# A change to a kernel

A Trainium2 kernel in raw Bass. Each change is traced through the code before it is run; then its result is given, and at the end why.

## The inputs

The reference program's inputs, by name, type and shape:

~~~text
x: float32 [16, 128, 1024]
ctx_4096: float32 [16, 128, 1024]
g_xattn: float32 [1]
g_ffn: float32 [1]
L0_xattn_weight: float32 [128, 128, 3]
L0_ffn_gate_w: float32 [1024, 8]
L0_ffn_up_w: float32 [1024, 2048]
L0_ffn_down_w: float32 [2048, 1024]
L0_ffn_fc1_w: float32 [1024, 512]
L0_ffn_fc2_w: float32 [512, 1024]
L0_ffn_expert_w: float32 [512, 512]
L0_ffn_ln_gamma: float32 [1024]
L0_ffn_ln_beta: float32 [1024]
~~~

## The kernel

This version passes the check below. Parts that the changes do not touch are left out, as marked.

~~~python
from contextlib import ExitStack
import concourse.bass as bass
from concourse import mybir
ALU = mybir.AluOpType
ACT = mybir.ActivationFunctionType
AX = mybir.AxisListType
F32 = mybir.dt.float32
F16 = mybir.dt.float16
BF16 = mybir.dt.bfloat16
I32 = mybir.dt.int32
RMAX = bass.bass_isa.ReduceOp.max
RADD = bass.bass_isa.ReduceOp.add
P = 128
# ... lines 14 to 19 left out
WX, WG, WF1, WUP, W2E, WDN = range(6)
LO, HI = 0, 1
def flamingo_block(nc, x, ctx, g_xattn, g_ffn, w_xattn, w_gate, w_up, w_down, w_fc1, w_fc2,
                   w_expert, ln_gamma, ln_beta, out):
    B, C, T = x.shape
    INT = w_up.shape[1]
    LAT = w_fc1.shape[1]
    NE = w_gate.shape[1]
    KB = T // P
    IT = INT // P
    LT = LAT // P
    BB = 4
    NB = B // BB
    TOK = BB * C
    UT = LT + IT
    HALF = T // 2
    G = 3
    NR = 4
    CH = T // 32
    UIN = 16 * G * G
    with ExitStack() as es:
# ... lines 41 to 44 left out
        def sem(name):
            return es.enter_context(nc.semaphore(name))
        pair_dram = nc.dram_tensor("pair_scratch", (UT, P, 2 * KB * P), F16, kind="Internal").ap()
        side_dram = nc.dram_tensor("side_scratch", (B * T + 2,), F32, kind="Internal").ap()
# ... lines 49 to 55 stand in the diff
        w2_raw = sb("w2", [P, LT, T], F32)
        w2 = w2_raw[:, :, :].bitcast(F16).rearrange("p l (s h) -> p l s h", s=2)
        gate = sb("gate", [P, KB, 2 * NE], F16)
        wx = sb("wx", [P, G, 2, P], F16)
        xT_f = sb("xT", [P, KB * TOK], F32)
# ... lines 61 to 68 left out
        lgb = sb("lgb", [P, LT * TOK + 2 * T], F32)
# ... lines 70 to 72 left out
        bet = lgb[:, LT * TOK + T:]
# ... lines 74 to 77 left out
        home = sb("home", [P, BB, T], F32)
# ... lines 79 to 81 left out
        hi_tmp = work[:, 1, :].bitcast(F16).rearrange("p (b h) -> p b h", b=2)
        y = sb("y", [P, T], F32)
        scr_a = sb("scr", [P, T], F32)
        sides_a = sb("sides", [P, T + 2], F32)
        side_a = sb("sim_side", [P, T + 2], F32)
        squares = [y[:, :].bitcast(BF16), sides_a[:, 0:T].bitcast(BF16)]
# ... lines 88 to 91 left out
        scr = [scr_a[:, :], spare[3][:, 0:T]]
# ... lines 93 to 97 left out
        sim_self = [ring_f[:, 3, :], bet]
# ... lines 99 to 110 left out
        amx = sb("amx", [P, 8], F32)
        fro = sb("fro", [P, LT + IT], F32)
        amr = sb("amr", [P, 8], F32)
        wexp = sb("wexp", [P, 8], I32)
        wsc = sb("wsc", [P, 8], F32)
# ... lines 116 to 122 left out
        LX, L1, LY = range(3)
# ... lines 124 to 141 left out
        dnraw_in = [sem(f"dnraw_in{k}") for k in range(IT)]
# ... lines 143 to 149 left out
        ring_in = [sem(f"ring_in{k}") for k in range(NR)]
        stg_out = [sem(f"stg_out{k}") for k in range(NR)]
# ... lines 152 to 154 left out
        amax_rdy, amax_all = sem("amax_rdy"), sem("amax_all")
        scale_rdy = sem("scale_rdy")
# ... lines 157 to 159 left out
        eT_done, eT_rdy = sem("eT_done"), sem("eT_rdy")
        w2_done, w2_out, w2_rdy = sem("w2_done"), sem("w2_out"), sem("w2_rdy")
# ... lines 162 to 168 stand in the diff
        pads_rdy = sem("pads_rdy")
        sums_done, s0_rdy, nrm_rdy, simo_rdy = sem("sums_done"), sem("s0_rdy"), sem("nrm_rdy"), sem("simo_rdy")
        var_rdy = [sem(f"var_rdy{k}") for k in range(3)]
# ... lines 172 to 178 stand in the diff
        relu_rdy, sq_hid, h_hi, h_rdy = sem("relu_rdy"), sem("sq_hid"), sem("h_hi"), sem("h_rdy")
        l_hi, l_rdy = sem("l_hi"), sem("l_rdy")
        gate_done, rw_rdy = sem("gate_done"), sem("rw_rdy")
        s_done, r_done, s_evac, r_evac = sem("s_done"), sem("r_done"), sem("s_evac"), sem("r_evac")
# ... lines 183 to 202 stand in the diff
            def ahead(value):
                return value if isinstance(value, int) else sp.snap(sp.to_reg(value))
# ... lines 205 to 220 left out
            def unfold_into(j):
                for g in range(G):
                    for k in range(G):
                        p0 = (k - P * g) % G
                        c0 = (P * g + p0) // G
                        num = (P - p0 + G - 1) // G
                        sp.dma_start(U[j % 2][p0:p0 + G * (num - 1) + 1:G, g, :, :],
                                     fp[j][c0:c0 + num, :, k:k + T]).then_inc(u_in[j % 2], 16)
            def sims_into(q, b):
                side = side_dram[bass.ds(q * T + 1, T + 1)].rearrange("(a t) -> a t", a=1)
                same = self_dram[bass.ds(q * T, T)].rearrange("(a t) -> a t", a=1)
                sp.dma_start(sim_side[b][:, 0:T + 1], side.broadcast_to([P, T + 1])).then_inc(sim_in[b], 16)
                sp.dma_start(sim_self[b], same.broadcast_to([P, T])).then_inc(sim_in[b], 16)
            def phase_a_loads(m, j):
# ... lines 235 to 237 left out
                rows, combined, hidden = ahead(32 * (m + 1)), ahead(q), ahead(IT * m)
                sp.wait_ge(f_rdy, f_count)
                sp.wait_ge(pads_rdy, pad_count)
                if j > 0:
                    sp.wait_ge(p_done, used)
                else:
                    sp.wait_ge(up_done, used)
# ... lines 245 to 251 stand in the diff
                if 1 <= j < BB - 1:
                    sp.wait_ge(home_rdy, BB * m + j)
                    load_x(m, j + 1, (j + 1) % 2)
            def first_unfold(j):
                sp.wait_ge(f_rdy, j + 1)
                sp.wait_ge(pads_rdy, 1)
                if j >= 2:
                    sp.wait_ge(p_done, 2 * (j - 1))
# ... lines 260 to 262 left out
            def first_sims(j):
                b = j % 2
# ... lines 265 to 271 stand in the diff
                sims_into(j, b)
            def up_half(n, phase_a, first=False):
                m = n + 1
                for t in range(UT):
                    if t == 0:
                        sp.wait_ge(p_done, 2 * BB * m)
                    if t == G:
                        sp.wait_ge(rs_rdy[L1], BB * m)
                    if t >= NR:
                        sp.wait_ge(up_done, UT * n + t - NR + 1)
                    if first and t < LT:
                        sp.wait_ge(fc1_out[t], 16)
                    elif first:
# ... lines 285 to 295 stand in the diff
                            load_ctx(m, 0)
                            sp.wait_ge(home_rdy, BB * m - 1)
                            load_x(m, 0, 0)
                            if not first:
# ... lines 300 to 311 stand in the diff
            sp.dma_start(g_col[:, 1:2], g_ffn.rearrange("(a b) -> a b", a=1).broadcast_to([P, 1]))\
                .then_inc(g_in, 16)
# ... lines 314 to 330 left out
            first_sims(0)
            first_sims(1)
# ... lines 333 to 345 stand in the diff
                up_half(n, True)
                for j in range(BB):
                    phase_a_loads(n + 1, j)
            up_half(NB - 1, False)
            sp.wait_ge(out_done, 16 * B)
        @block.gpsimd
        def _(pool):
            def products(m, j):
                q = BB * m + j
                pool.wait_ge(ctx_in, 16 * (q - BB + 1))
                if j > 0:
                    pool.wait_ge(prod_used, 2 * q - 1)
                else:
                    pool.wait_ge(u_in[0], UIN * (q - 2))
                pool.tensor_tensor(sides_a[:, 0:T - 1], scr[0][:, 0:T - 1], scr[0][:, 1:T], ALU.mult)
                pool.memset(sides_a[:, T - 1:T], 0.0)
                pool.drain().then_inc(prod1, 1)
                pool.tensor_tensor(scr[0], scr[0], scr[0], ALU.mult).then_inc(prod0, 1)
# ... lines 364 to 366 left out
            def pads(m):
                pool.wait_ge(part_rdy, m + 1)
                pad(0)
                pool.drain().then_inc(pads_rdy, 1)
            def finish(n, j):
# ... lines 372 to 374 left out
                pool.tensor_tensor(y[:, :], y[:, :], home[:, j, :], ALU.add)
                pool.drain().then_inc(y_fin, 1)
            def keep(m, j):
# ... lines 378 to 388 stand in the diff
            pool.memset(fold[:, :], 0.0)
# ... lines 390 to 403 left out
            for j in range(BB):
# ... lines 405 to 410 left out
                if j == 2:
                    pool.wait_ge(amax_rdy, 1)
                    pool.partition_all_reduce(amr[:, WX:WG + 1], amx[:, WX:WG + 1], P, RMAX)\
# ... lines 414 to 446 stand in the diff
                    if phase_a:
                        keep(n + 1, j)
            up_half(0, first=True)
            down_half(0, True)
            with pool.Fori(1, NB - 1) as n:
                up_half(n)
# ... lines 453 to 455 left out
        def _(act):
            def std(k, q):
                act.wait_ge(var_rdy[k], q + 1)
# ... lines 459 to 462 left out
            def f_pairs(m, j):
# ... lines 464 to 466 left out
                act.wait_ge(rs_rdy[LX], q + 1)
# ... lines 468 to 476 left out
                act.activation(scr[b], x_buf[j] if first else work[:, j % 2, :], ACT.Identity,
                               bias=rs[:, LX, 1:2] if not first else rs_x[:, 1, j:j + 1],
                               scale=rs[:, LX, 0:1] if not first else rs_x[:, 0, j:j + 1])
                act.drain()
                act.activation(fp[j if first else 0][:, 0, 1:T + 1], scr[b], ACT.Copy).then_inc(f_hi, 1)
            def x1_normal(m, j):
                first = isinstance(m, int) and m == 0
                q = BB * m + j
                act.wait_ge(rs_rdy[L1], q + 1)
                act.activation(scr[j % 2 if first else 0], x_buf[j] if first else work[:, j % 2, :],
                               ACT.Identity, bias=rs[:, L1, 1:2], scale=rs[:, L1, 0:1]).then_inc(xn_rdy, 1)
            def xt_his(m, j, h):
                bank = psM[:, :] if isinstance(m, int) and m == 0 else psP[:, h, :]
                act.wait_ge(tr_done, 2 * (BB * m + j) + h + 1)
                act.activation(xT[:, 4 * h:4 * h + 4, 0, P * j:P * j + P],
                               bank.rearrange("p (k t) -> p k t", k=4), ACT.Copy).then_inc(xt_hi, 1)
            def finish(n, j):
                q = BB * n + j
                std(LY, q)
                act.wait_ge(rs_rdy[LY], q + 1)
                act.activation(y[:, :], y[:, :], ACT.Identity, bias=rs[:, LY, 1:2],
                               scale=rs[:, LY, 0:1]).then_inc(y_nrm, 1)
# ... lines 499 to 501 left out
            def take_s(n, j, phase_a):
                act.wait_ge(s_done, BB * n + j + 1)
                if not (isinstance(n, int) and BB * n + j == 0):
                    act.wait_ge(out_done, 16 * (BB * n + j))
                act.activation(y[:, :], psS[:, :], ACT.Copy, scale=c_s).then_inc(s_evac, 1)
            def up_half(n, phase_a, first=False):
                m = n + 1
                for t in range(UT):
                    if first and t < NR:
                        for it in range(NR * t, NR * t + NR):
                            tile_hi(it)
                            if it > 0:
                                tile_out(it - 1)
                        if t == NR - 1:
                            tile_out(IT - 1)
                    if first and t == LT + 8:
                        for k in range(NR):
                            act.wait_ge(stg_out[k], 16 * (IT // NR))
                    act.wait_ge(up_done, UT * n + t + 1)
                    bank = up_bank[t % NR]
                    if t < LT:
                        act.activation(lat[:, t, 0, :], bank, ACT.Copy, scale=2.0 ** LAT_SHIFT)\
                            .then_inc(l_hi, 1)
                    else:
                        i = IT * n + t - LT
                        buf = hbuf[:, t % 2, :]
                        if t >= LT + 2:
                            act.wait_ge(h_rdy, i - 1)
                        act.activation(buf, bank, ACT.Relu, scale=2.0 ** HID_SHIFT).then_inc(relu_rdy, 1)
                        act.wait_ge(sq_hid, i + 1)
                        act.activation(hT[:, t - LT, 0, :], buf, ACT.Copy).then_inc(h_hi, 1)
                    if phase_a and t == SUMS_T + 1:
# ... lines 534 to 561 stand in the diff
                    act.wait_ge(stg_out[it % NR], 16 * (it // NR))
                act.activation(staging[:, it % NR, 0, :, :], up_raw[:, :, P * it:P * it + P], ACT.Copy,
                               scale=wsc[:, WUP:WUP + 1]).then_inc(stg_hi, 1)
            def tile_out(it):
                act.wait_ge(stg_rdy, it + 1)
                act.dma_start(pair_dram[LT + it], staging[:, it % NR].rearrange("p s k i -> p (s k i)"))\
                    .then_inc(stg_out[it % NR], 16)
            def down_half(n, phase_a):
# ... lines 570 to 585 left out
            def load_up(k):
                act.dma_start(up_raw[:, k, :], w_up[k * P:(k + 1) * P, :]).then_inc(upraw_in[k], 16)
            def up_squares(k):
                n = UP_ORDER.index(k)
                act.wait_ge(upraw_in[k], 16)
                if n >= 2:
                    act.wait_ge(sq_used, n - 1)
                elif n == 1:
                    act.wait_ge(u_in[0], UIN)
                act.activation(squares[n % 2], up_raw[:, k, :], ACT.Square).then_inc(sq_rdy, 1)
            def w2_evac(l):
                act.wait_ge(w2_done, l + 1)
                if l == 2:
# ... lines 599 to 604 stand in the diff
                act.wait_ge(prod1, j + 1)
                act.activation(ctx_first[:, j, :], ctx_first[:, j, :], ACT.Square).then_inc(prod0, 1)
                if j == 0:
                    act.wait_ge(var_rdy[LX], BB)
                    act.activation(sd_x[:, 1, :], sd_x[:, 0, :], ACT.Sqrt).then_inc(std_rdy[LX], BB)
                f_pairs(0, j)
                if j == 1:
                    for k in range(LT):
                        act.wait_ge(eT_done, k + 1)
                        act.activation(ET[:, k, :], up_bank[k], ACT.Copy).then_inc(eT_rdy, 1)
                if j == 2:
                    act.wait_ge(scale_rdy, 1)
                    act.wait_ge(wxT_done, 1)
                    act.activation(wx[:, :, 0, :], psM[:, 0:G * P].rearrange("p (g o) -> p g o", g=G), ACT.Copy,
                                   scale=wsc[:, WX:WX + 1]).then_inc(wx_hi, 1)
                    act.activation(gate[:, :, 0:NE], gate_raw, ACT.Copy, scale=wsc[:, WG:WG + 1])\
                        .then_inc(gate_hi, 1)
# ... lines 622 to 628 stand in the diff
            norms(0)
            act.wait_ge(scale_rdy, 2)
            act.wait_ge(part_rdy, 1)
            for t in range(LT):
                act.activation(fc1_staging[:, t, 0], fc1_raw[:, :, P * t:P * t + P], ACT.Copy,
                               scale=wsc[:, WF1:WF1 + 1]).then_inc(fc1_hi, 1)
            for t in range(LT):
# ... lines 636 to 644 stand in the diff
                std(L1, j)
                x1_normal(0, j)
# ... lines 647 to 662 stand in the diff
                act.wait_ge(u_in[b], 2 * UIN)
            act.wait_ge(home_rdy, BB)
            up_half(0, True, first=True)
            down_half(0, True)
            with act.Fori(1, NB - 1) as n:
                up_half(n, True)
                down_half(n, True)
            up_half(NB - 1, False)
            down_half(NB - 1, False)
        @block.vector
        def _(dve):
            def stats(k, src, mvk, sdk):
# ... lines 675 to 679 left out
                dve.tensor_scalar(sdk[:, 0:1], mvk[:, 1:2], LN_EPS, None, ALU.add).then_inc(var_rdy[k], 1)
            def scale_bias(k, q, scale, mvk, sdk, rsk):
# ... lines 682 to 693 left out
                dve.drain().then_inc(rs_rdy[k], 1)
# ... lines 695 to 697 left out
            def sum_products(m, j, which):
                first = isinstance(m, int) and m == 0
                q = BB * m + j
                if which == 1:
                    dve.wait_ge(prod1, q + 1)
                    if j == 0 and not (isinstance(m, int) and m <= 1):
                        dve.wait_ge(out_done, 16 * BB * (m - 1))
                    src = prod_first[j % 2] if first else sides_a[:, 0:T]
                else:
                    dve.wait_ge(prod0, q + 1)
                    src = ctx_first[:, j, :] if first else scr[0]
                dve.transpose(y[:, :], src).then_inc(prod_used, 1)
                dve.drain()
                dve.tensor_reduce(part[:, which, CH * j:CH * j + CH],
                                  y[:, :].rearrange("p (c a) -> p c a", a=32), AX.X, ALU.add)
                if which == 0 and j == BB - 1:
                    dve.drain().then_inc(part_rdy, 1)
                else:
                    dve.drain()
# ... lines 717 to 742 left out
            def f_los(m, j):
                first = isinstance(m, int) and m == 0
                f, pair = (scr[j % 2], fp[j]) if first else (scr[0], fp[0])
# ... lines 746 to 748 left out
            def combine(m, j):
# ... lines 750 to 757 left out
                for h in range(2):
                    t0 = HALF * h
                    dve.wait_ge(p_done, 2 * q + h + 1)
                    xh = xr[:, t0:t0 + HALF]
                    left, right = scr[b][:, 0:HALF], scr[b][:, HALF:T]
                    same = sim_self[b][:, t0:t0 + HALF]
                    dve.scalar_tensor_tensor(out=left, in0=psP[:, 0, :], scalar=c_x,
                                             in1=sim_side[b][:, t0:t0 + HALF], op0=ALU.mult, op1=ALU.mult)
                    dve.scalar_tensor_tensor(out=same, in0=psP[:, 1, :], scalar=c_x, in1=same,
                                             op0=ALU.mult, op1=ALU.mult)
                    dve.scalar_tensor_tensor(out=right, in0=psP[:, 2, :], scalar=c_x,
# ... lines 769 to 781 stand in the diff
                normalise(LX, BB * m + j, work[:, j % 2, :], 2.0 ** LOG_ACT)
            def x_stats_first():
                for j in range(BB):
                    dve.wait_ge(x_in[j] if j < 2 else x_tail_in[j - 2], 16)
                    for h in range(2):
                        dve.bn_stats(st_x[:, j, h, :], x_buf[j][:, HALF * h:HALF * h + HALF])
# ... lines 788 to 793 left out
                dve.drain().then_inc(var_rdy[LX], BB)
# ... lines 795 to 808 left out
                dve.drain().then_inc(rs_rdy[LX], BB)
            def xt_los(m, j, halves=(0, 1)):
                for h in halves:
                    bank = psM[:, :] if isinstance(m, int) and m == 0 else psP[:, h, :]
                    dve.wait_ge(xt_hi, 2 * (BB * m + j) + h + 1)
                    dst = xT[:, 4 * h:4 * h + 4, :, P * j:P * j + P]
                    dve.tensor_tensor(dst[:, :, 1, :], bank.rearrange("p (k t) -> p k t", k=4),
                                      dst[:, :, 0, :], ALU.subtract).then_inc(xt_rdy, 1)
# ... lines 817 to 825 left out
            def take_r(n, j):
# ... lines 827 to 829 left out
                dve.scalar_tensor_tensor(out=y[:, :], in0=psR[:, :], scalar=rw[:, j:j + 1], in1=y[:, :],
                                         op0=ALU.mult, op1=ALU.add).then_inc(r_evac, 1)
# ... lines 832 to 834 left out
            def routing(n):
# ... lines 836 to 839 left out
                dve.tensor_tensor(lg[:, :, :], lg[:, :, :], lgp[:, :, 1, :], ALU.add)
# ... lines 841 to 844 left out
                dve.tensor_tensor(rw[:, :], top[:, :, 0], top[:, :, 1], ALU.add)
# ... lines 846 to 857 stand in the diff
                                         scalar=wsc[:, WUP:WUP + 1], in1=staging[:, it % NR, 0, :, :],
                                         op0=ALU.mult, op1=ALU.subtract).then_inc(stg_rdy, 1)
            def norm_scale(k, c0, c1, turn):
                dve.tensor_reduce(amx[:, k:k + 1], fro[:, c0:c1], AX.X, ALU.add)
                dve.drain().then_inc(amax_rdy, 1)
                dve.wait_ge(amax_all, turn)
                pow2(k, k + 1, amr[:, k:k + 1], 2.0 ** -24, 63.5)
            def up_half(n, phase_a, first=False):
                m = n + 1
                for t in range(UT):
                    bank = up_bank[t % NR]
                    if first and t < NR:
                        for it in range(NR * t, NR * t + NR):
                            tile_lo(it)
                    if t < LT:
                        dve.wait_ge(l_hi, LT * n + t + 1)
                        dve.scalar_tensor_tensor(out=lat[:, t, 1, :], in0=bank, scalar=2.0 ** LAT_SHIFT,
                                                 in1=lat[:, t, 0, :], op0=ALU.mult, op1=ALU.subtract)\
                            .then_inc(up_evac, 1)
                    else:
                        i = IT * n + t - LT
                        dve.wait_ge(relu_rdy, i + 1)
                        dve.scalar_tensor_tensor(out=hbuf[:, t % 2, :], in0=bank, scalar=0.0,
# ... lines 881 to 890 stand in the diff
                                          ALU.subtract).then_inc(h_rdy, 1)
                    if phase_a and t == SUMS_T + 1:
                        cosines(m)
                    if phase_a and t == LNX_T:
                        x_stats(m, 0)
                    if first and t == SCALE_T:
                        dve.wait_ge(dn_sq, IT)
                        norm_scale(WDN, LT, LT + IT, 4)
                        dve.tensor_scalar(coef[:, 4:5], wp[:, WUP:WUP + 1], wp[:, WUP:WUP + 1],
                                          wp[:, WDN:WDN + 1], ALU.mult, ALU.mult)
# ... lines 901 to 909 stand in the diff
                for j in range(BB):
                    if phase_a:
# ... lines 912 to 914 left out
                    if phase_a:
# ... lines 916 to 923 left out
            for j in range(BB):
                sum_products(0, j, 1)
                if j == 0:
# ... lines 927 to 929 left out
                    dve.drain().then_inc(amax_rdy, 1)
                sum_products(0, j, 0)
                if j == 1:
                    dve.wait_ge(amax_all, 1)
                    pow2(WX, WG + 1, amr[:, WX:WG + 1], 2.0 ** -23, 0.0)
                    dve.drain().then_inc(scale_rdy, 1)
# ... lines 936 to 940 left out
            dve.scalar_tensor_tensor(out=wx[:, :, 1, :], in0=psM[:, 0:G * P].rearrange("p (g o) -> p g o", g=G),
                                     scalar=wsc[:, WX:WX + 1], in1=wx[:, :, 0, :], op0=ALU.mult,
                                     op1=ALU.subtract).then_inc(wx_rdy, 1)
# ... lines 944 to 948 left out
            dve.wait_ge(amax_all, 2)
            pow2(WF1, WF1 + 1, amr[:, WF1:WF1 + 1], 2.0 ** -24, 63.5)
            dve.drain().then_inc(scale_rdy, 1)
            for t in range(LT):
                dve.wait_ge(fc1_hi, t + 1)
                dve.scalar_tensor_tensor(out=fc1_staging[:, t, 1], in0=fc1_raw[:, :, P * t:P * t + P],
                                         scalar=wsc[:, WF1:WF1 + 1], in1=fc1_staging[:, t, 0],
                                         op0=ALU.mult, op1=ALU.subtract).then_inc(fc1_rdy, 1)
# ... lines 957 to 965 left out
            dve.drain().then_inc(scale_rdy, 1)
            xt_los(0, BB - 1)
            dve.wait_ge(w2_sq, LT)
# ... lines 969 to 973 left out
            dve.drain().then_inc(scale_rdy, 1)
# ... lines 975 to 982 left out
        def _(pe):
# ... lines 984 to 990 left out
            def xattn(m, j, h):
# ... lines 992 to 994 left out
                if h == 1:
                    pe.wait_ge(comb, 2 * q + 1)
                elif first:
                    pe.wait_ge(u_in[b], UIN * (j // 2 + 1))
                    if j > 0:
                        pe.wait_ge(comb, 2 * j)
# ... lines 1001 to 1008 left out
                mm.then_inc(p_done, 1)
# ... lines 1010 to 1026 left out
            def up_half(n, phase_a):
                m = n + 1
                pe.wait_ge(xt_rdy, 2 * BB * m)
                for t in range(UT):
                    pe.wait_ge(ring_in[t % NR], 16 * (n * (UT // NR) + t // NR + 1))
                    if t >= NR:
                        pe.wait_ge(up_evac, UT * n + t - NR + 1)
                    elif not (isinstance(n, int) and n == 0):
                        pe.wait_ge(s_evac if t < 2 else r_evac, BB * n)
                    for k in range(KB):
                        for a, b in ((0, 0), (0, 1), (1, 0)):
                            mm = pe.matmul(up_bank[t % NR], ring[:, t % NR, a, k, :], xT[:, k, b, :],
                                           start=(k == 0 and a == 0 and b == 0),
                                           stop=(k == KB - 1 and a == 1))
                    mm.then_inc(up_done, 1)
                    if phase_a and t == SUMS_T:
                        if not (isinstance(n, int) and n == 0):
                            pe.wait_ge(rw_rdy, n)
                        quadrant_sums(m)
                if phase_a:
                    pe.wait_ge(simo_rdy, m + 1)
                for j in range(BB):
                    c0 = 128 + 2 * NE * j
                    for k in range(KB):
                        pe.matmul(psM[:, c0:c0 + 2 * NE], xT[:, k, 0, P * j:P * j + P], gate[:, k, :],
                                  start=(k == 0), stop=False, skip_group_check=True)
# ... lines 1053 to 1060 stand in the diff
                                           dn[:, i, b, HALF * h:HALF * h + HALF],
                                           start=(i == 0 and a == 0 and b == HI),
                                           stop=(i == IT - 1 and a == 1))
                return mm
            def routed(j):
                for l in range(LT):
                    for a, b in ((0, HI), (0, LO), (1, HI)):
                        for h in range(2):
                            mm = pe.matmul(psR[:, HALF * h:HALF * h + HALF], lat[:, l, a, P * j:P * j + P],
                                           w2[:, l, b, HALF * h:HALF * h + HALF],
                                           start=(l == 0 and a == 0 and b == HI),
                                           stop=(l == LT - 1 and a == 1))
                return mm
            def down_half(n, phase_a, first=False):
                m = n + 1
                for j in range(BB):
                    q = BB * n + j
                    if j == 0:
# ... lines 1079 to 1094 stand in the diff
                    if phase_a:
                        turn(m, j)
# ... lines 1097 to 1118 left out
            def column_norms(k):
                n = UP_ORDER.index(k)
                pe.wait_ge(sq_rdy, n + 1)
                if n == 0:
                    pe.wait_ge(w2_out, LT)
                for b in range(4):
                    mm = pe.matmul(up_bank[b], ones_b[:, :], squares[n % 2][:, 512 * b:512 * b + 512],
                                   start=(n == 0), stop=(n == KB - 1), skip_group_check=True)
                mm.then_inc(sq_used, 1)
# ... lines 1128 to 1135 left out
            for j in range(BB):
                for k in UP_SQ[j]:
                    column_norms(k)
                if j < BB - 1:
                    xattn(0, j + 1, 0)
# ... lines 1141 to 1146 stand in the diff
            up_half(0, True)
            down_half(0, True, first=True)
            with pe.Fori(1, NB - 1) as n:
                up_half(n, True)
                down_half(n, True)
            up_half(NB - 1, False)
# ... lines 1153 to 1170 left out
~~~

## The check

Each version is built for the chip and then run in the instruction-level simulator with its race detector on. The run must end, and the outputs must be finite and agree with the reference within bounds. A version can fail by a data race, a semaphore race, a deadlock, NaN or inf, wrong values, a read of memory that it has not written, or a refusal by the build. The simulator fills memory that was never written with NaN and refuses most reads of bytes that still belong to an earlier tile.

## Change 1, to the kernel above

~~~diff
--- before.py
+++ after.py
@@ -49,7 +49,6 @@
         self_dram = nc.dram_tensor("self_scratch", (B * T,), F32, kind="Internal").ap()
         big = sb("big", [P, IT * T], F32)
         up_raw = big[:, :].rearrange("p (k i) -> p k i", k=KB)
-        dn_raw = big[:, :].rearrange("p (c h) -> p c h", c=IT)
         dn = big[:, :].bitcast(F16).rearrange("p (c s h) -> p c s h", c=IT, s=2)
         fc2_raw = big[:, 0:LT * T].rearrange("p (m h) -> p m h", m=LT)
         fc1_raw = big[:, (KB - 2) * INT:].rearrange("p (k l) -> p k l", k=KB)
@@ -162,7 +161,9 @@
         fc1_hi, fc1_rdy, w2_sq, dn_sq = sem("fc1_hi"), sem("fc1_rdy"), sem("w2_sq"), sem("dn_sq")
         sq_rdy, sq_used, norms_read = sem("sq_rdy"), sem("sq_used"), sem("norms_read")
         stg_hi, stg_rdy = sem("stg_hi"), sem("stg_rdy")
-        pair_hi, pair_lo, pair_rdy = sem("pair_hi"), sem("pair_lo"), sem("pair_rdy")
+        w2_hi, w2_lo = sem("w2_hi"), sem("w2_lo")
+        dn_hi = sem("dn_hi")
+        dn_rdy = [sem(f"dn_rdy{k}") for k in range(2)]
         prod1, prod0 = sem("prod1"), sem("prod0")
         prod_used = sem("prod_used")
         part_rdy = sem("part_rdy")
@@ -172,7 +173,7 @@
         std_rdy = [sem(f"std_rdy{k}") for k in range(3)]
         rs_rdy = [sem(f"rs_rdy{k}") for k in range(3)]
         f_hi, f_rdy = sem("f_hi"), sem("f_rdy")
-        p_done, comb = sem("p_done"), sem("comb")
+        p_done, comb, left_sum = sem("p_done"), sem("comb"), sem("left_sum")
         xn_rdy, tr_done, xt_hi, xt_rdy = sem("xn_rdy"), sem("tr_done"), sem("xt_hi"), sem("xt_rdy")
         home_rdy = sem("home_rdy")
         up_done, up_evac = sem("up_done"), sem("up_evac")
@@ -183,20 +184,28 @@
         y_nrm, y_fin = sem("y_nrm"), sem("y_fin")
         SIM_T = 2
         UP_ORDER = [2, 3, 4, 5, 6, 7, 0, 1]
-        UP_SQ = ((), (2, 3, 4), (5, 6, 7), (0, 1))
+        UP_SQ = ((), (3,), (5, 6), (0, 1))
+        UP_SQ_MID = ((2,), (4,), (7,), ())
         SUMS_T = 16
         LNX_T = 18
-        DN_ORDER = list(range(0, IT, 2)) + list(range(1, IT, 2))
-        DLOAD_T, DSQ_T = NR, 6
-        PAIRS_AT = {4: (0, 2), 5: (2, 4), 14: (4, 6), 15: (6, 8), 16: (8, 11), 17: (11, 14),
-                    18: (14, 17), 19: (17, 20)}
-        SCALE_T = 14
+        W2_SPLIT = {4: (0, 2), 5: (2, 4)}
+        DN_LOAD = {4: (0, 2), 5: (2, 5), 6: (5, 8), 7: (8, 11), 8: (11, 14), 9: (14, 16)}
+        DN_SQUARE = {t + 2: c for t, c in DN_LOAD.items()}
+        SCALE_T = 12
+        DN_SPLIT = {13: (0, 2), 14: (2, 4), 15: (4, 6), 16: (6, 9), 17: (9, 12), 18: (12, 14), 19: (14, 16)}
+        SIM_STEP = 3
         S_CUTS = (9, 12)
-        def pair_chunk(c):
-            if c < LT:
-                return w2_raw[:, c, :], w2[:, c], W2E
-            d = DN_ORDER[c - LT]
-            return dn_raw[:, d, :], dn[:, d], WDN
+        def sim_tile(first, j):
+            return NR + SIM_STEP * j if first else SIM_T + 4 * j
+        def dn_raw(c):
+            if c < IT - 2:
+                return big[:, (c + 2) * T:(c + 3) * T]
+            return lgb[:, LT * TOK + (c - IT + 2) * T:LT * TOK + (c - IT + 3) * T]
+        def dn_lo(engine, c):
+            engine.wait_ge(dn_hi, c + 1)
+            engine.scalar_tensor_tensor(out=dn[:, c, LO, :], in0=dn_raw(c), scalar=wsc[:, WDN:WDN + 1],
+                                        in1=dn[:, c, HI, :], op0=ALU.mult, op1=ALU.subtract)\
+                .then_inc(dn_rdy[c % 2], 1)
         block = es.enter_context(nc.Block())
         @block.sync
         def _(sp):
@@ -245,7 +254,7 @@
                 unfold_into(0)
                 sp.wait_ge(simrow_out, rows)
                 if j > 0:
-                    sp.wait_ge(rs_rdy[L1], combined)
+                    sp.wait_ge(var_rdy[L1], combined)
                 else:
                     sp.wait_ge(h_rdy, hidden)
                 sims_into(q, 0)
@@ -265,7 +274,7 @@
                 sp.wait_ge(simrow_out, 32)
                 sp.wait_ge(edge_out, 16)
                 if j >= 2:
-                    sp.wait_ge(rs_rdy[L1], j - 1)
+                    sp.wait_ge(var_rdy[L1], j - 1)
                 if j == 0:
                     sp.wait_ge(wxT_done, 1)
                     sp.wait_ge(gate_w_rdy, 1)
@@ -285,11 +294,6 @@
                         sp.wait_ge(stg_out[t % NR], 16 * ((t - LT) // NR + 1))
                     sp.dma_start(ring_f[:, t % NR, :].bitcast(F16), pair_dram[t])\
                         .then_inc(ring_in[t % NR], 16)
-                    if first and DLOAD_T <= t < DLOAD_T + IT // 2:
-                        for c in DN_ORDER[2 * (t - DLOAD_T):2 * (t - DLOAD_T) + 2]:
-                            sp.wait_ge(stg_rdy, IT // 2 if c % 2 == 0 else IT)
-                            sp.dma_start(dn_raw[:, c, :], w_down[P * c:P * c + P, :])\
-                                .then_inc(dnraw_in[c], 16)
                     if phase_a:
                         if t == NR - 1:
                             sp.wait_ge(tr_done, 2 * BB * m)
@@ -300,12 +304,12 @@
                                 sp.wait_ge(home_rdy, BB * m)
                                 load_x(m, 1, 1)
                         for j in range(1, BB):
-                            if t == 4 * j + 5:
+                            if t == sim_tile(first, j) + (2 if first else 3):
                                 load_ctx(m, j)
                 if phase_a:
                     store_sims(m)
                     if first:
-                        sp.wait_ge(pair_rdy, LT + IT)
+                        sp.wait_ge(dn_sq, IT)
                         load_x(m, 1, 1)
             sp.dma_start(g_col[:, 0:1], g_xattn.rearrange("(a b) -> a b", a=1).broadcast_to([P, 1]))\
                 .then_inc(g_in, 16)
@@ -333,13 +337,13 @@
             for j in range(2, BB):
                 first_unfold(j)
                 first_sims(j)
-            sp.wait_ge(p_done, 2 * BB)
-            sp.wait_ge(rs_rdy[L1], BB)
+            up_half(0, True, first=True)
+            for k in range(2):
+                sp.wait_ge(dn_rdy[k], IT // 2)
             sp.dma_start(gam, ln_gamma.rearrange("(a h) -> a h", a=1).broadcast_to([P, T]))\
                 .then_inc(gb_in, 16)
             sp.dma_start(bet, ln_beta.rearrange("(a h) -> a h", a=1).broadcast_to([P, T]))\
                 .then_inc(gb_in, 16)
-            up_half(0, True, first=True)
             for j in range(BB):
                 phase_a_loads(1, j)
             with sp.Fori(1, NB - 1) as n:
@@ -378,11 +382,11 @@
                 pool.wait_ge(rs_rdy[L1], BB * m + j + 1)
                 pool.wait_ge(xn_rdy, BB * m + j + 1)
                 pool.tensor_tensor(home[:, j, :], work[:, j % 2, :], bet, ALU.add).then_inc(home_rdy, 1)
-            def move_his(c0, c1):
-                for c in range(c0, c1):
-                    pool.wait_ge(pair_lo, c + 1)
-                    pool.tensor_scalar(pair_chunk(c)[1][:, HI, :], hi_tmp[:, c % 2, :], 1.0, 1.0, ALU.mult,
-                                       ALU.mult).then_inc(pair_rdy, 1)
+            def move_w2():
+                for l in range(LT):
+                    pool.wait_ge(w2_lo, l + 1)
+                    pool.tensor_scalar(w2[:, l, HI, :], hi_tmp[:, l % 2, :], 1.0, 1.0, ALU.mult,
+                                       ALU.mult).then_inc(w2_rdy, 1)
             pool.memset(zeros[:, :], 0.0)
             pool.memset(ident[:, :], 0.0)
             pool.memset(ones_b[:, :], 1.0)
@@ -414,33 +418,43 @@
                         .then_inc(amax_all, 1)
             pool.wait_ge(amax_rdy, 2)
             pool.partition_all_reduce(amr[:, WF1:WF1 + 1], amx[:, WF1:WF1 + 1], P, RADD).then_inc(amax_all, 1)
-            for j in range(BB):
+            def keep_first(j):
                 if j == 2:
                     pool.wait_ge(w2_done, LT)
                 pool.wait_ge(xn_rdy, j + 1)
                 pool.tensor_scalar(home[:, j, :], x_buf[j], 1.0, 1.0, ALU.mult, ALU.mult)\
                     .then_inc(home_rdy, 1)
+            for j in range(BB):
+                for h in range(2):
+                    pool.wait_ge(comb, 2 * j + h + 1)
+                    left, same = scr[j % 2][:, 0:HALF], sim_self[j % 2][:, HALF * h:HALF * h + HALF]
+                    pool.tensor_tensor(left, left, same, ALU.add).then_inc(left_sum, 1)
+                    if j > 0 and h == 0:
+                        keep_first(j - 1)
+            keep_first(BB - 1)
             pool.wait_ge(amax_rdy, 3)
             pool.partition_all_reduce(amr[:, W2E:W2E + 1], amx[:, W2E:W2E + 1], P, RADD).then_inc(amax_all, 1)
             def up_half(n, first=False):
+                for j in range(BB):
+                    products(n + 1, j)
+                    if first and j == 0:
+                        move_w2()
                 if first:
+                    pool.wait_ge(amax_rdy, 4)
+                    pool.partition_all_reduce(amr[:, WDN:WDN + 1], amx[:, WDN:WDN + 1], P, RADD)\
+                        .then_inc(amax_all, 1)
+                    for c in range(1, 4, 2):
+                        dn_lo(pool, c)
+                pads(n + 1)
+                if first:
+                    for c in range(5, IT, 2):
+                        dn_lo(pool, c)
                     pool.wait_ge(gb_in, 32)
                     pool.tensor_scalar(gam, gam, th[:, 1:2], 1.0, ALU.mult, ALU.mult)
                     pool.tensor_scalar(bet, bet, th[:, 1:2], 1.0, ALU.mult, ALU.mult)
                     pool.drain()
-                for j in range(BB):
-                    products(n + 1, j)
-                    if first and j == 0:
-                        move_his(0, LT)
-                    if first and j <= 1:
-                        for k in range(2 * j, 2 * j + 2):
-                            pool.tensor_tensor(home[:, k, :], home[:, k, :], bet, ALU.add)
-                if first:
-                    pool.wait_ge(amax_rdy, 4)
-                    pool.partition_all_reduce(amr[:, WDN:WDN + 1], amx[:, WDN:WDN + 1], P, RADD)\
-                        .then_inc(amax_all, 1)
-                    move_his(LT, LT + IT)
-                pads(n + 1)
+                    for k in range(BB):
+                        pool.tensor_tensor(home[:, k, :], home[:, k, :], bet, ALU.add)
             def down_half(n, phase_a):
                 for j in range(BB):
                     finish(n, j)
@@ -534,28 +548,32 @@
                         norms(m)
                     if phase_a and t == LNX_T:
                         std(LX, BB * m)
-                    if first and DSQ_T <= t < DSQ_T + IT // 2:
-                        if t == DSQ_T:
-                            act.wait_ge(pair_rdy, LT)
-                        for c in range(2 * (t - DSQ_T), 2 * (t - DSQ_T) + 2):
-                            act.wait_ge(dnraw_in[DN_ORDER[c]], 16)
-                            act.activation(hi_tmp[:, 0, :].bitcast(BF16), dn_raw[:, DN_ORDER[c], :], ACT.Square,
+                    if first:
+                        for c in range(*DN_LOAD.get(t, (0, 0))):
+                            act.dma_start(dn_raw(c), w_down[P * c:P * c + P, :]).then_inc(dnraw_in[c], 16)
+                        for l in range(*W2_SPLIT.get(t, (0, 0))):
+                            w2_split_hi(l)
+                        for c in range(*DN_SQUARE.get(t, (0, 0))):
+                            if c == 0:
+                                act.wait_ge(w2_rdy, LT)
+                            act.wait_ge(dnraw_in[c], 16)
+                            act.activation(hi_tmp[:, 0, :].bitcast(BF16), dn_raw(c), ACT.Square,
                                            accum_out=fro[:, LT + c:LT + c + 1])
                             act.drain().then_inc(dn_sq, 1)
-                    if first and t in PAIRS_AT:
-                        for c in range(*PAIRS_AT[t]):
-                            chunk_hi(c)
-            def chunk_hi(c):
-                raw, _, k = pair_chunk(c)
-                act.wait_ge(scale_rdy, 4 if c < LT else 5)
+                        for c in range(*DN_SPLIT.get(t, (0, 0))):
+                            dn_split_hi(c)
+            def w2_split_hi(l):
+                act.wait_ge(scale_rdy, 4)
+                if l >= 2:
+                    act.wait_ge(w2_rdy, l - 1)
+                act.activation(hi_tmp[:, l % 2, :], w2_raw[:, l, :], ACT.Copy, scale=wsc[:, W2E:W2E + 1])\
+                    .then_inc(w2_hi, 1)
+            def dn_split_hi(c):
+                act.wait_ge(scale_rdy, 5)
                 if c >= 2:
-                    act.wait_ge(pair_rdy, c - 1)
-                else:
-                    act.wait_ge(home_rdy, BB)
-                if c == LT:
-                    act.wait_ge(dn_sq, IT)
-                act.activation(hi_tmp[:, c % 2, :], raw, ACT.Copy, scale=wsc[:, k:k + 1])\
-                    .then_inc(pair_hi, 1)
+                    act.wait_ge(dn_rdy[c % 2], c // 2)
+                act.activation(dn[:, c, HI, :], dn_raw(c), ACT.Copy, scale=wsc[:, WDN:WDN + 1])\
+                    .then_inc(dn_hi, 1)
             def tile_hi(it):
                 act.wait_ge(scale_rdy, 3)
                 if it >= NR:
@@ -599,6 +617,9 @@
                     act.wait_ge(part_rdy, 1)
                 act.activation(w2_raw[:, l, :], (psS if l % 2 == 0 else psR)[:, :], ACT.Copy)\
                     .then_inc(w2_out, 1)
+            def w2_squares(l):
+                act.activation(squares[0][:, 0:T], w2_raw[:, l, :], ACT.Square, accum_out=fro[:, l:l + 1])
+                act.drain().then_inc(w2_sq, 1)
             act.wait_ge(g_in, 32)
             act.activation(th[:, :], g_col[:, :], ACT.Tanh).then_inc(tanh_rdy, 1)
             for j in range(BB):
@@ -622,7 +643,7 @@
                     act.wait_ge(f1_in, 16)
                     act.activation(fc1_junk, fc1_raw, ACT.Square, accum_out=amx[:, WF1:WF1 + 1])\
                         .then_inc(amax_rdy, 1)
-            for k in UP_ORDER[0:4]:
+            for k in UP_ORDER[0:2]:
                 load_up(k)
             w2_evac(0)
             w2_evac(1)
@@ -636,9 +657,11 @@
                 act.wait_ge(fc1_rdy, t + 1)
                 act.dma_start(pair_dram[t], fc1_staging[:, t].rearrange("p s k i -> p (s k i)"))\
                     .then_inc(fc1_out[t], 16)
-            for k in UP_ORDER[4:6]:
+            w2_evac(2)
+            for l in range(3):
+                w2_squares(l)
+            for k in UP_ORDER[2:4]:
                 load_up(k)
-            w2_evac(2)
             for j in range(BB):
                 for k in UP_SQ[j]:
                     up_squares(k)
@@ -647,16 +670,19 @@
                 if j == 0:
                     for t in range(LT):
                         act.wait_ge(fc1_out[t], 16)
-                xt_his(0, j, 0)
-                xt_his(0, j, 1)
                 if j == 0:
                     w2_evac(3)
+                    w2_squares(3)
+                xt_his(0, j, 0)
+                if j == 0:
+                    for k in UP_ORDER[4:6]:
+                        load_up(k)
+                for k in UP_SQ_MID[j]:
+                    up_squares(k)
+                xt_his(0, j, 1)
+                if j == 1:
                     for k in UP_ORDER[6:8]:
                         load_up(k)
-                    for l in range(LT):
-                        act.activation(squares[0][:, 0:T], w2_raw[:, l, :], ACT.Square,
-                                       accum_out=fro[:, l:l + 1])
-                        act.drain().then_inc(w2_sq, 1)
             act.wait_ge(tr_done, 2 * BB)
             act.wait_ge(rs_rdy[L1], BB)
             for b in range(2):
@@ -769,13 +795,16 @@
                                              in1=sim_side[b][:, t0 + 1:t0 + HALF + 1], op0=ALU.mult,
                                              op1=ALU.mult)
                     dve.drain().then_inc(comb, 1)
-                    dve.tensor_tensor(left, left, same, ALU.add)
+                    if not first:
+                        dve.tensor_tensor(left, left, same, ALU.add)
                     dve.tensor_tensor(xh, xh, right, ALU.add)
+                    if first and j > 0:
+                        xt_los(0, j - 1, (h,))
                     dve.drain()
+                    if first:
+                        dve.wait_ge(left_sum, 2 * j + h + 1)
                     dve.tensor_tensor(xh, xh, left, ALU.add)
                     dve.drain()
-                    if first and j > 0:
-                        xt_los(0, j - 1, (h,))
                 normalise(L1, q, xr, 2.0 ** LOG_ACT)
             def x_stats(m, j):
                 dve.wait_ge(x_in[j % 2], (2 * m + j // 2) * 16)
@@ -846,12 +875,11 @@
                 dve.drain()
                 dve.tensor_scalar(rw[:, :], rw[:, :], c_r, None, ALU.mult)
                 dve.drain()
-            def chunk_lo(c):
-                raw, pair, k = pair_chunk(c)
-                dve.wait_ge(pair_hi, c + 1)
-                dve.scalar_tensor_tensor(out=pair[:, LO, :], in0=raw, scalar=wsc[:, k:k + 1],
-                                         in1=hi_tmp[:, c % 2, :], op0=ALU.mult, op1=ALU.subtract)\
-                    .then_inc(pair_lo, 1)
+            def w2_split_lo(l):
+                dve.wait_ge(w2_hi, l + 1)
+                dve.scalar_tensor_tensor(out=w2[:, l, LO, :], in0=w2_raw[:, l, :], scalar=wsc[:, W2E:W2E + 1],
+                                         in1=hi_tmp[:, l % 2, :], op0=ALU.mult, op1=ALU.subtract)\
+                    .then_inc(w2_lo, 1)
             def tile_lo(it):
                 dve.wait_ge(stg_hi, it + 1)
                 dve.scalar_tensor_tensor(out=staging[:, it % NR, 1, :, :], in0=up_raw[:, :, P * it:P * it + P],
@@ -881,10 +909,9 @@
                                                  in1=hbuf[:, t % 2, :], op0=ALU.max, op1=ALU.mult)
                         dve.drain().then_inc(up_evac, 1)
                         dve.drain().then_inc(sq_hid, 1)
-                    if phase_a and t >= SIM_T and (t - SIM_T) % 4 == 0 and (t - SIM_T) // 4 < BB:
-                        sum_products(m, (t - SIM_T) // 4, 1)
-                    if phase_a and t >= SIM_T and (t - SIM_T) % 4 == 1 and (t - SIM_T) // 4 < BB:
-                        sum_products(m, (t - SIM_T) // 4, 0)
+                    for j in range(BB if phase_a else 0):
+                        if t in (sim_tile(first, j), sim_tile(first, j) + 1):
+                            sum_products(m, j, 1 if t == sim_tile(first, j) else 0)
                     if t >= LT:
                         dve.wait_ge(h_hi, i + 1)
                         dve.tensor_tensor(hT[:, t - LT, 1, :], hbuf[:, t % 2, :], hT[:, t - LT, 0, :],
@@ -901,9 +928,12 @@
                         dve.drain()
                         dve.tensor_scalar(c_s, coef[:, 4:5], 2.0 ** -17, None, ALU.mult)
                         dve.drain().then_inc(scale_rdy, 1)
-                    if first and t in PAIRS_AT:
-                        for c in range(*PAIRS_AT[t]):
-                            chunk_lo(c)
+                    if first:
+                        for l in range(*W2_SPLIT.get(t, (0, 0))):
+                            w2_split_lo(l)
+                        for c in range(*DN_SPLIT.get(t, (0, 0))):
+                            if c % 2 == 0:
+                                dn_lo(dve, c)
                 routing(n)
             def down_half(n, phase_a):
                 m = n + 1
@@ -1053,8 +1083,10 @@
                         mm = pe.matmul(psM[:, c0:c0 + NE], xT[:, k, 1, P * j:P * j + P], gate[:, k, 0:NE],
                                        start=False, stop=(k == KB - 1), skip_group_check=True)
                 mm.then_inc(gate_done, 1)
-            def shared(j, i0, i1):
+            def shared(j, i0, i1, first=False):
                 for i in range(i0, i1):
+                    if first:
+                        pe.wait_ge(dn_rdy[i % 2], i // 2 + 1)
                     for a, b in ((0, HI), (0, LO), (1, HI)):
                         for h in range(2):
                             mm = pe.matmul(psS[:, HALF * h:HALF * h + HALF], hT[:, i, a, P * j:P * j + P],
@@ -1079,16 +1111,16 @@
                         pe.wait_ge(up_evac, UT * (n + 1))
                         pe.wait_ge(h_rdy, IT * (n + 1))
                         if first:
-                            pe.wait_ge(pair_rdy, LT + IT)
+                            pe.wait_ge(w2_rdy, LT)
                     else:
                         pe.wait_ge(s_evac, q)
-                    shared(j, 0, S_CUTS[0])
+                    shared(j, 0, S_CUTS[0], first and j == 0)
                     if phase_a:
                         xattn(m, j, 0)
-                    shared(j, *S_CUTS)
+                    shared(j, *S_CUTS, first and j == 0)
                     if phase_a:
                         xattn(m, j, 1)
-                    shared(j, S_CUTS[1], IT).then_inc(s_done, 1)
+                    shared(j, S_CUTS[1], IT, first and j == 0).then_inc(s_done, 1)
                     if j > 0:
                         pe.wait_ge(r_evac, q)
                     routed(j).then_inc(r_done, 1)
@@ -1141,6 +1173,8 @@
                 turn_first(j, 0)
                 if j < BB - 1:
                     xattn(0, j + 1, 1)
+                for k in UP_SQ_MID[j]:
+                    column_norms(k)
                 turn_first(j, 1)
             pe.wait_ge(gate_w_rdy, 1)
             pe.wait_ge(norms_read, 1)
~~~

### Trace

1. The diff, hunk by hunk.
 - `dn_raw` moves: chunk c lies in `big` two slots above `dn` chunk c, and chunks 14 and 15 lie in `lgb` (`gam`, `bet`).
 - New semaphores: `w2_hi`, `w2_lo`, `dn_hi`, `dn_rdy[0..1]`, `left_sum`.
 - New schedules: `UP_SQ`, `UP_SQ_MID`, `W2_SPLIT`, `DN_LOAD`, `DN_SQUARE`, `DN_SPLIT`, SCALE_T 12, `sim_tile`.
 - SP: the sims loads wait on `var_rdy[L1]`, the w_down loads leave SP, and the gamma/beta loads move after `up_half(0)`.
 - Pool: `move_w2`, the left/same add, odd `dn_lo`, and a later bet fold.
 - ACT: w_down DMAs, `w2_split_hi`, `dn_split_hi`, `w2_squares`, and reordered `load_up` and squares.
 - DVE: `left_sum`, earlier `xt_los`, `w2_split_lo`, even `dn_lo`.
 - PE: per-chunk `dn_rdy` waits and `UP_SQ_MID` norms.

2. Sizes. `xt_his` uses four 128-wide blocks per half, so T=1024, KB=8. `up_bank` squares cover 4x512=2048, so INT=2048 and IT=16. `DN_LOAD` covers 0..15. The S cuts and `W2_SPLIT` (0..3) fit LT=4, UT=20.

3. Does the sliding layout overwrite raw data? `dn[:, c]` covers floats cT..(c+1)T, which is where raw c-2 sits. `dn_split_hi(c)` waits `dn_rdy[c % 2] >= c // 2`. For c=2 that is 1 on parity 0 (chunk 0 done). For c=9 it is 4 on parity 1 (chunks 1,3,5,7 done). For c=15 it is 7 (through 13). Each parity has one incrementing engine, DVE for even and Pool for odd. `dn_lo` waits `dn_hi >= c+1` before it writes the LO half. Chunks 0 and 1 overwrite dead `up_raw`.

4. Do the w_down loads hit live `up_raw`? At t=3 ACT runs `tile_out(15)`, which waits `stg_rdy >= 16`, so every tile's hi and lo reads are finished before the t=4 DMAs. Chunk 15 lands in `bet`, which is `sim_self[1]`. ACT has waited `rs_rdy[L1] >= 4`, and DVE got there past `left_sum`, so Pool's reads are over as well.

5. Can up_half(0) deadlock? DVE at t=12 waits `dn_sq` 16, whose squares run at t=6..11, then `amax_all` 4. Pool reaches that reduction after `products(1, 3)`, which needs `prod_used >= 13` (DVE t=10) and the fourth ctx load. SP issues that load at t=13+2=15, where it needs `up_done >= 12`. DVE has already evacuated tile 12, so PE can supply it. The inner waits of `load_ctx` are left out. Next, t=13 splits 0 and 1, t=14 splits 2 and 3, and Pool does chunks 1 and 3 before `pads`, whose `part_rdy` comes from DVE t=14. Then 5 onward follow, so `dn_split_hi(7)` at t=16 is fed. No cycle appears.

6. w2 split: hi(2) at t=5 waits `w2_rdy >= 1`. Pool's move 0 needs `w2_lo` 1 from DVE t=4. ACT waits `w2_rdy` 4 before it reuses `hi_tmp[:, 0]`. SP's load into `work[:, 1]` waits `dn_sq` 16, which follows both uses of `hi_tmp`. That is ordered.

7. SP no longer waits `rs_rdy[L1]` before ring tile 0. `up_half` itself waits `p_done` 8 at t=0 and `rs_rdy[L1]` 4 at t=3, where slot 3 (`sim_self[0]`) is written. The other aliases of slots 0 to 2 are in lines left out, and no printed line shows a conflict.

8. Combine in the first batch: `comb` comes from a drain, Pool adds left += same and increments `left_sum`, and DVE waits 2j+h+1 before the final add. Meanwhile DVE touches only xh, right, xT and `psM`. `var_rdy[L1]` for item j-2 follows those waits, so the sims reload is ordered behind Pool's read.

9. Squares order: MID (2), then 3, MID 4, then 5, 6, MID 7, then 0, 1, which is `UP_ORDER`. PE issues the same sequence. `load_up` of 6 and 7 follows the `fc1_rdy` waits, and that of 0 and 1 follows `w2_done` 4.

10. Where does `w2_squares` sit? It reads `w2_raw[:, l, :]`, which `w2_evac(l)` writes on the same engine. Before the j loop ACT runs `w2_evac(2)` and then squares 0, 1, 2, each ending in `act.drain()`. Squares(2) reads the data of evac(2) after two drains, and squares(1) has one drain before it. For l=0 the write lies several waits back.

11. For l=3 the new lines are
 `w2_evac(3)`
 `w2_squares(3)`
 back to back. The evac ends in `act.activation(w2_raw[:, l, :], ...).then_inc(w2_out, 1)`, with its wait before the write. The square begins at once with `act.activation(squares[0][:, 0:T], w2_raw[:, l, :], ACT.Square, ...)`. Its drain comes after the read. No wait on `w2_out` and no drain lies between them. In the earlier version squares 0, 1 and 2, each with a drain, ran between evac(3) and squares(3).

12. Does queue order close it? ScalarE issues strictly in order, but the Trainium skill (VectorE: DVE Perf Modes) says issue order does not make a same-engine read-after-write safe. It measured stale reads, a ScalarE accumulator output used as the next op's scale among them. This exact pair of full-tile activations is not listed there. The kernel treats such pairs as needing an order: in `f_pairs`, `act.activation(scr[b], ...)`, `act.drain()`, then the read of `scr[b]`. In `up_half` the re-read of `buf` stands behind `sq_hid`. So the write and read of `w2_raw[:, 3, :]` are unordered.

13. Remaining: Pool's `dn_lo` has only SBUF operands (`big`/`lgb`, `wsc`), so no PSUM rule is touched. PE's `shared(..., first)` waits `dn_rdy[i%2] >= i//2+1`, and `routed` follows `w2_rdy` 4. SP sends gamma and beta after both `dn_rdy` reach 8, so raw 14 and 15 are dead.

14. Weighing: one fault stands, met on every schedule because two adjacent ScalarE instructions write and then read `w2_raw[:, 3, :]` with nothing between. It comes in the prologue, ahead of all the new w_down work. Possible wrong values in the w2 norm would come later. The forecast is a data race report; the residual doubt is whether the detector flags this same-engine pair.

Verdict before the run: it fails with a data race (chance of passing: 14 in 100).

### Result

The version was refused by the build.

~~~text
ValueError: I-738: Engine Pool is invalid for TensorScalarPtr instruction. Must be DVE. A scalar_tensor_tensor runs only on the Vector engine (DVE), and the compiler refuses the program. Use nc.vector.scalar_tensor_tensor
  line 355, in flamingo_block: @block.gpsimd
  line 463, in _: up_half(0, first=True)
  line 447, in up_half: dn_lo(pool, c)
  line 206, in dn_lo: engine.scalar_tensor_tensor(out=dn[:, c, LO, :], in0=dn_raw(c), scalar=wsc[:, WDN:WDN + 1],
~~~

## Trying a fix

Message I-738 refuses `scalar_tensor_tensor` on engine Pool. Line 206 is its body in `dn_lo`; line 447 is the call `dn_lo(pool, c)` for chunks 1 and 3, reached from line 463. The change brought in that call. The loop `range(5, IT, 2)` repeats the slip for chunks 5 to 15. Step 13 looked only at operand memory. Pool still has to form raw times `wsc` minus HI and raise `dn_rdy[1]` once per odd chunk. A `tensor_scalar` into the raw chunk, a drain and a `tensor_tensor` supply that; moving the chunks to DVE would undo the intended split. Raw c is free to overwrite, since `dn_hi` at c + 1 follows its last ScalarE read. Separately, steps 11 and 12 found `w2_evac(3)` unordered before `w2_squares(3)`; a drain belongs there.

~~~diff
--- before.py
+++ after.py
@@ -383,4 +383,10 @@
                 pool.wait_ge(xn_rdy, BB * m + j + 1)
                 pool.tensor_tensor(home[:, j, :], work[:, j % 2, :], bet, ALU.add).then_inc(home_rdy, 1)
+            def dn_lo_odd(c):
+                pool.wait_ge(dn_hi, c + 1)
+                pool.tensor_scalar(dn_raw(c), dn_raw(c), wsc[:, WDN:WDN + 1], 1.0, ALU.mult, ALU.mult)
+                pool.drain()
+                pool.tensor_tensor(dn[:, c, LO, :], dn_raw(c), dn[:, c, HI, :], ALU.subtract)\
+                    .then_inc(dn_rdy[c % 2], 1)
             def move_w2():
                 for l in range(LT):
@@ -445,9 +451,9 @@
                         .then_inc(amax_all, 1)
                     for c in range(1, 4, 2):
-                        dn_lo(pool, c)
+                        dn_lo_odd(c)
                 pads(n + 1)
                 if first:
                     for c in range(5, IT, 2):
-                        dn_lo(pool, c)
+                        dn_lo_odd(c)
                     pool.wait_ge(gb_in, 32)
                     pool.tensor_scalar(gam, gam, th[:, 1:2], 1.0, ALU.mult, ALU.mult)
@@ -673,4 +679,5 @@
                 if j == 0:
                     w2_evac(3)
+                    act.drain()
                     w2_squares(3)
                 xt_his(0, j, 0)
~~~

Pool now issues only forms it already uses, a `tensor_scalar` with a pointer scalar and a `tensor_tensor`. The count on `dn_rdy[1]` stays 8, and chunk c + 2 replaces raw c only after it. The in-place product costs no space. New risks are the mixed fp32 and fp16 inputs on Pool and faults the refusal hid, since no instruction of the changed schedule has run yet; aliases in left-out lines are the main doubt. Passing is somewhat likelier than not. Chance of passing: 62 in 100.

The patched version passed the check.

The run confirms that the build accepts Pool's new forms, mixed dtypes included, and that the schedule passes; it was not run on a chip. The patch cures the fault and gives up the single instruction per odd chunk. The drain before `w2_squares(3)` was not tested alone. The forecast's "chunk c + 2 replaces raw c" fails for c = 15: the load of `bet` replaces it, after `dn_rdy[1]` reaches `IT // 2`.

## Why change 1 failed

Legality belongs to the pair of instruction and engine: the rule, which the build's message states, reserves the fused form for the Vector engine, wherever the operands lie. Before the change `chunk_lo` kept that form on `dve`, for even and odd chunks alike, and Pool's `move_his` copied with `tensor_scalar`. A helper that takes `engine` as an argument removed that separation.

On a chip. The build refuses this version, so no program exists and nothing reaches a chip.

The trace in hindsight. Step 13 is true in what it says of the operands, but incomplete. It cleared Pool's `dn_lo` with "only SBUF operands", which checks the memory and leaves the instruction unchecked. Step 3 likewise accepted "DVE for even and Pool for odd" from the semaphore counts alone.

The printed code gave a warning: every other printed `scalar_tensor_tensor` is `dve.scalar_tensor_tensor`, while Pool's other printed elementwise arithmetic uses `tensor_tensor`, as in `products`, and `tensor_scalar`, as in `move_w2`. That contrast is evidence rather than the rule, but it marked this call as the new one.

Step 14 is false where it says "one fault stands": it missed the illegal instruction. Its forecast of a race report failed with that, since a build refusal comes before any simulated access. The missing order that steps 11 and 12 found, `w2_evac(3)` followed at once by `w2_squares(3)`, is visible in the code. The patched version closes it with a drain, so whether the detector reports the gap was never run. The recounted numbers of steps 3, 5 and 6 hold.

To carry over. When a change moves work to another engine through a helper that takes the engine as an argument, expand each call and check that the exact instruction is legal on that engine, apart from its operands' memory and its semaphores.
